# A change to a kernel

A Trainium2 kernel in raw Bass. Each change is traced through the code before it is run; then its result is given, and at the end why.

## The inputs

From the reference program:

~~~python
kernel_name = 'mk_gps_d2_gnn_r8_21a7ee'
~~~

The reference program's inputs, by name, type and shape:

~~~text
x: float32 [1250, 512]
src: int32 [20000]
dst: int32 [20000]
edge_attr_8: float32 [20000, 8]
L0_gnn_ln_g: float32 [512]
L0_gnn_ln_b: float32 [512]
L0_gnn_Wq: float32 [512, 512]
L0_gnn_bq: float32 [512]
L0_gnn_Wk: float32 [512, 512]
L0_gnn_bk: float32 [512]
L0_gnn_Wv: float32 [512, 512]
L0_gnn_bv: float32 [512]
L0_gnn_W1: float32 [512, 512]
L0_gnn_b1: float32 [512]
L0_gnn_W2: float32 [512, 512]
L0_gnn_b2: float32 [512]
L0_mix_Wqkv: float32 [1536, 512]
L0_mix_Wout: float32 [512, 512]
L0_mix_bout: float32 [512]
L0_ffn_Wg: float32 [512, 8]
L0_ffn_bg: float32 [8]
L0_ffn_W1: float32 [8, 512, 256]
L0_ffn_b1: float32 [8, 256]
L0_ffn_W2: float32 [8, 256, 512]
L0_ffn_b2: float32 [8, 512]
L1_gnn_W1l: float32 [512, 512]
L1_gnn_b1l: float32 [512]
L1_gnn_W1r: float32 [512, 512]
L1_gnn_W2l: float32 [512, 512]
L1_gnn_b2l: float32 [512]
L1_gnn_W2r: float32 [512, 512]
L1_gnn_ln1_w: float32 [512]
L1_gnn_ln1_b: float32 [512]
L1_gnn_ln2_w: float32 [512]
L1_gnn_ln2_b: float32 [512]
L1_mix_Wq: float32 [512, 512]
L1_mix_Wk: float32 [512, 512]
L1_mix_Wv: float32 [512, 512]
L1_mix_Wo: float32 [512, 512]
L1_mix_bo: float32 [512]
L1_mix_proj: float32 [266, 64]
L1_ffn_Wg: float32 [512, 16]
L1_ffn_bg: float32 [16]
L1_ffn_We: float32 [16, 512, 512]
L1_ffn_be: float32 [16, 512]
~~~

## The kernel

This version passes the check below. Parts that the changes do not touch are left out, as marked.

~~~python
from collections import namedtuple
from contextlib import ExitStack
import concourse.bass as bass
from concourse import mybir
import numpy as np
P = 128
N = 1250
D = 512
E = 20000
H = 8
HD = D // H
NT = 10
NP = NT * P
LAST = N - (NT - 1) * P
KC = D // P
GRP = [(0, 4), (4, 4), (8, 2)]
CH = [(0, 512), (512, 512), (1024, 256)]
EP = 125
ET = E // EP
ST = 176
TILES = 166
# ... lines 22 to 28 stand in the diff
BLOCKS = (2 * N + EXP0 * (P - 1)) // P
EXP1 = 16
SCALE = float(HD) ** -0.5
BIG = 1.0e30
LN_EPS = 1e-5
F32 = mybir.dt.float32
F32R = mybir.dt.float32r
BF16 = mybir.dt.bfloat16
F16 = mybir.dt.float16
I32 = mybir.dt.int32
# ... lines 39 to 42 left out
def constants():
    i = np.arange(P)
    c = np.zeros((P, 1056 + BITS), np.float32)
# ... lines 46 to 61 left out
    c[:, 1056:1056 + BITS] = 2.0 ** np.arange(BITS)
    return c, np.broadcast_to(np.arange(NP, dtype=np.float16), (P, NP)).copy()
class Build:
    def __init__(self, nc, a, out):
        self.nc, self.a, self.out, self.stage = nc, a, out, 0
        self.where = {}
    def over(self, name, new, shape, dt=F32, words=0):
        return self.nc.alloc_sbuf_tensor_at(f"s{self.stage}_{new}", shape, dt, offset=self.where[name] + 4 * words)
    def tools(self, ctx, sems):
        nc = self.nc
        self.stage = n = self.stage + 1
        def sb(name, shape, dt=F32):
            self.where[name] = -(-nc.sbuf_base // 32) * 32
            return ctx.enter_context(nc.sbuf_tensor(f"s{n}_{name}", shape, dt))
        ps = lambda name, shape, dt=F32: ctx.enter_context(nc.psum_tensor(f"s{n}_{name}", shape, dt))
        self.held = held = []
        ctx.callback(self.clear, held)
        s = namedtuple("Semaphores", sems)(*[self.semaphore(f"{n}_{self.stage}") for n in sems.split()])
        return sb, ps, s
# ... lines 81 to 84 left out
    def semaphore(self, name):
        self.held.append(self.nc.alloc_semaphore(name))
        return self.held[-1]
def chain(eng, sem):
    n = [0]
    def link(ins):
        n[0] += 1
        ins.then_inc(sem, 1)
        eng.wait_ge(sem, n[0])
# ... lines 94 to 129 left out
        last = nc.tensor.transpose(dst[:, t * P:(t + 1) * P], rows[:, t0 + t, c * P:(c + 1) * P], ident)
    fill.done(last)
class Norm:
# ... lines 133 to 135 left out
    def stats(self, link, rows, stats_sem):
# ... lines 137 to 156 left out
class RowNorm:
# ... lines 158 to 160 left out
    def stats(self, dve, link, rows, n):
# ... lines 162 to 177 left out
def row_chunks(w):
    return w.rearrange("(c p) n -> p c n", p=P)
def bcast(v, parts=P):
    return v.rearrange("(a n) -> a n", a=1).broadcast_to([parts, v.shape[0]])
def prepare(b, top):
    nc, a = b.nc, b.a
    psb, _, _ = b.tools(top, "")
    b.cst = psb("cst", [P, 1056 + BITS])
    b.iota_h = psb("iota_h", [P, NP], F16)
    b.starts = psb("starts", [1, 16], I32)
    b.steps = psb("steps", [1, TILES // BITS + 1], I32)
    b.cols = psb("cols", [P, 28])
    b.deg = psb("deg", [P, NT])
    b.few = psb("few", [1, 1], I32)
    b.R0 = psb("R0", [P, NT, D])
    b.xnT = psb("xnT", [P, KC, NP])
    b.rs = psb("rs", [P, NT])
    b.q_dram = nc.dram_tensor("q_dram", (NP, D), F32).ap()
    b.k_dram = nc.dram_tensor("k_dram", (NP, D), F32).ap()
    b.v_dram = nc.dram_tensor("v_dram", (NP, D), F32).ap()
    b.rec_dram = nc.dram_tensor("rec_dram", (P * ST, RW), F32).ap()
# ... lines 199 to 213 stand in the diff
        kv_out = [b.semaphore(f"kv_out{i}") for i in range(4)]
        WB = EP + 2 * LO
        oh = sb("oh", [P, ET, HI + LO], BF16)
# ... lines 217 to 222 stand in the diff
        hist_reg = sb("hist", [P, LO * ET], BF16)
        hist = hist_reg[:HI, :].rearrange("p (l t) -> p l t", l=LO)
        lnb = b.over("hist", "lnb", [P, KC, P])
        cum_reg = sb("cum", [P, LO * ET])
        cum = cum_reg[:HI, :].rearrange("p (l t) -> p l t", l=LO)
        w = [sb("w0", [P, KC, D]), cum_reg[:, 0:KC * D].rearrange("p (c n) -> p c n", c=KC)]
# ... lines 229 to 233 left out
        before = sb("before", [EP, EP], BF16)
        picks = [sb(f"pick{i}", [EP, 3, WB]) for i in range(2)]
        hilo = b.over("pick0", "hilo", [EP, 2, ET], I32)
        off = sb("off", [HI, 4])
        off_i = sb("off_i", [HI, 2], I32)
        place_f = sb("place_f", [EP, 12])
        pos = sb("pos", [EP, 3, 12], I32)
        bank = [ps(f"bank{i}", [P, D]) for i in range(8)]
        totals = bank[7]
        FULL = (NT - 1) * P
# ... lines 244 to 249 stand in the diff
        fills_after = lambda g: FILLS[2 * (g - 2):2 * (g - 1)] if g >= 2 else []
        block = ctx.enter_context(nc.Block())
        @block.sync
        def _(sp):
            sp.dma_start(ids_i[:, 0, :], a["src"].rearrange("(p t) -> p t", p=EP)).then_inc(s.ids_in, 16)
            sp.dma_start(cst[:, :], a["c_cst"]).then_inc(s.cst_in, 16)
            sp.dma_start(ids_i[:, 1, :], a["dst"].rearrange("(p t) -> p t", p=EP)).then_inc(s.ids_in, 16)
            sp.dma_start(b.R0[:, 0:NT - 1, :], a["x"][0:FULL].rearrange("(t p) d -> p t d", p=P)).then_inc(s.x_in, 16)
            sp.wait_ge(s.zeroed, 1)
            sp.dma_start(b.R0[0:LAST, NT - 1, :], a["x"][FULL:N]).then_inc(s.x_in, 16)
            sp.dma_start(b.cols[:, :], a["c_cols"]).then_inc(s.gb_in, 16)
            sp.wait_ge(s.pad_ready, 1)
            for j in range(4):
                sp.dma_start(b.rec_dram.rearrange("(p t) w -> p t w", p=P)[:, j * ST // 4:(j + 1) * ST // 4, :],
                             pad[:, :, :]).then_inc(s.pad_out, 16)
            sp.dma_start(rec[:, :, 4:RW], a["edge_attr_8"].rearrange("(p t) h -> p t h", p=EP)).then_inc(s.ew_in, 16)
            sp.dma_start(w[0][:, :, :], row_chunks(a[PROJ[0][0]])).then_inc(w_in[0], 16)
            sp.dma_start(bias[:, 0, :], bcast(a[PROJ[0][1]])).then_inc(w_in[0], 16)
            sp.dma_start(b.iota_h[:, :], a["c_iota"]).then_inc(s.iota_in, 16)
# ... lines 269 to 274 stand in the diff
                    sp.wait_ge(s.kv_sb, n + 1)
                    sp.dma_start(PROJ[i][2][j * P:(j + 1) * P, :], kvs[:, n % 4, :]).then_inc(kv_out[n % 4], 16)
            for i in range(4):
                sp.wait_ge(kv_out[i], 16 * len(range(i, 2 * NT, 4)))
            sp.wait_ge(s.iota_in, 16)
        @block.gpsimd
        def _(pool):
            nc.gpsimd.memset(pad[:, :, :], 0.0).then_inc(s.zero_in, 1)
            pool.wait_ge(s.zero_in, 1)
            nc.gpsimd.memset(ohT[64:HI + LO, :, EP:WB], 0.0).then_inc(s.zero_in, 1)
# ... lines 285 to 289 left out
            pool.wait_ge(s.ew_in, 16)
            pool.wait_ge(s.pad_out, 64)
            for t in range(SORTED_EARLY):
                if t % 12 == 0:
                    pool.wait_ge(s.ids, t // 12 + 1)
                nc.gpsimd.indirect_dma_start(
                    out=b.rec_dram, out_offset=bass.IndirectOffsetOnAxis(ap=rowid[:, t:t + 1], axis=0),
                    in_=rec[:, t, :], in_offset=None).then_inc(b.scattered, 16)
        @block.scalar
        def _(act):
            n = [0]
            def take():
                n[0] += 1
                act.wait_ge(s.tp, n[0])
                return bank[(n[0] - 1) % 4]
            for k in range(HISTS):
                src = take()
                nc.scalar.activation(hist[:, :, 32 * k:32 * k + 32], src[:HI, :].rearrange("p (t l) -> p l t", t=32),
                                     ACT.Copy).then_inc(s.tp_free, 1)
            act.wait_ge(s.stats, 1)
            nc.scalar.activation(ln[:, 0, :], ln[:, 0, :], ACT.Sqrt).then_inc(s.roots, 1)
            for g in range(TURNS):
                src = take()
                nc.scalar.activation(ohT[:, 8 * g:8 * g + 8, 0:EP],
                                     src[:, :].bitcast(BF16)[:HI + LO, :].rearrange("p (t e) -> p t e", t=8)[:, :, 0:EP],
                                     ACT.Copy).then_inc(s.tp_free, 1)
            act.wait_ge(s.stats, 2)
            nc.scalar.activation(ln[:, 3, :], ln[:, 3, :], ACT.Sqrt).then_inc(s.root2, 1)
            act.wait_ge(s.scaled, 1)
            act.wait_ge(s.pad_out, 64)
            for t in range(NT):
                nc.scalar.activation(xn[:, t, :], b.R0[:, t, :], ACT.Identity, scale=ln[:, 1, t:t + 1],
                                     bias=ln[:, 2, t:t + 1]).then_inc(s.xn, 1)
            act.wait_ge(s.gb_in, 16)
            for t0, nt in GRP:
                for c in range(KC):
# ... lines 326 to 328 left out
                    nc.scalar.activation(b.xnT[:, c, cols], src[:, 0:nt * P], ACT.Copy).then_inc(s.tp_free, 1)
        @block.vector
        def _(dve):
            link = chain(dve, s.chain_v)
            v = nc.vector
            v.memset(b.R0[96:P, NT - 1, :], 0.0).then_inc(s.zeroed, 1)
            dve.wait_ge(s.ids_in, 32)
            v.tensor_scalar(hilo[:, 0, :], ids_i[:, 0, :], 4, None, ALU.logical_shift_right)
            link(v.tensor_scalar(hilo[:, 1, :], ids_i[:, 0, :], LO - 1, None, ALU.bitwise_and))
            dve.wait_ge(s.cst_in, 16)
            QT = ET // 4
            for part in range(4):
                t = slice(part * QT, (part + 1) * QT)
                v.tensor_tensor(oh[:EP, t, 0:HI], hilo[:, 0, t].unsqueeze(2).broadcast_to([EP, QT, HI]),
                                cst[:EP, 256:256 + HI].unsqueeze(1).broadcast_to([EP, QT, HI]), ALU.is_equal)
                v.tensor_tensor(oh[:EP, t, HI:], hilo[:, 1, t].unsqueeze(2).broadcast_to([EP, QT, LO]),
                                cst[:EP, 256 + HI:256 + HI + LO].unsqueeze(1).broadcast_to([EP, QT, LO]),
                                ALU.is_equal).then_inc(s.onehot, 1)
            v.tensor_copy(identb[:, :], ident).then_inc(s.consts, 1)
            v.tensor_scalar(before[:, :], cst[:EP, 128:128 + EP], cst[:EP, 603:604], None, ALU.is_lt)
            dve.wait_ge(s.x_in, 32)
            for t in range(NT):
                last = v.bn_stats(st[:, t, :], b.R0[:, t, :])
# ... lines 352 to 355 left out
            v.tensor_scalar_add(ln[:, 0, :], mv[:, :, 1], LN_EPS).then_inc(s.stats, 1)
            dve.wait_ge(s.tp_free, HISTS)
            link(v.tensor_tensor_scan(cum.rearrange("p l t -> p (l t)"), hist.rearrange("p l t -> p (l t)"),
                                      hist.rearrange("p l t -> p (l t)"), 0.0, ALU.add, ALU.max))
            link(v.tensor_copy(off[:, 0:1], cum[:, LO - 1, ET - 1:ET]))
            v.engine_nop().then_inc(s.counted, 1)
            dve.wait_ge(s.roots, 1)
# ... lines 363 to 365 left out
            v.engine_nop().then_inc(s.scaled, 1)
# ... lines 367 to 381 left out
            v.tensor_copy(rec[:, :, 2].bitcast(I32), ids_i[:, 1, :])
            v.tensor_copy(rec[:, :, 3], ids_i[:, 0, :])
            link(v.tensor_scalar(hilo[:, 0, :], ids_i[:, 0, :], P - 1, None, ALU.bitwise_and))
            link(v.tensor_copy(rec[:, :, 0], hilo[:, 0, :]))
            v.engine_nop().then_inc(s.rec_ready, 1)
            n = [0]
            def place(g):
                t0 = 12 * g
                nt = sum(k for _, k in GROUPS[g])
                for t, k in GROUPS[g]:
                    src = bank[4 + n[0] % 4][:EP, 0:k * WB].rearrange("p (t e) -> p t e", t=k)
# ... lines 393 to 395 left out
                    v.scalar_tensor_tensor(out=pick[:, 0:k, 0:EP], in0=src[:, :, 0:EP], scalar=1.5,
                                           in1=before[:, :].unsqueeze(1).broadcast_to([EP, k, EP]), op0=ALU.is_ge, op1=ALU.mult)
                    v.tensor_tensor(pick[:, 0:k, EP:WB].rearrange("p t (i l) -> p t i l", i=2),
                                    src[:, :, EP:WB].rearrange("p t (i l) -> p t i l", i=2),
                                    oh[:EP, t:t + k, HI:].unsqueeze(2).broadcast_to([EP, k, 2, LO]), ALU.mult).then_inc(s.mm_free, 1)
# ... lines 401 to 408 left out
            def project(i, t):
# ... lines 410 to 412 left out
                if t < 0:
                    dve.wait_ge(w_in[i], 32)
# ... lines 415 to 425 left out
            link(v.tensor_tensor(ln[:, 3, :], mv[:, :, 1], ln[:, 1, :], ALU.mult))
            link(v.tensor_tensor(ln[:, 3, :], ln[:, 3, :], ln[:, 1, :], ALU.mult))
            link(v.tensor_scalar_add(ln[:, 3, :], ln[:, 3, :], LN_EPS))
            v.engine_nop().then_inc(s.stats, 1)
            place(1)
            dve.wait_ge(s.gb_in, 16)
# ... lines 432 to 438 stand in the diff
                place(g)
                for i, t in fills_after(g):
                    project(i, t)
        @block.tensor
        def _(pe):
            n, m = [0], [0]
            def take():
                n[0] += 1
                if n[0] > 4:
                    pe.wait_ge(s.tp_free, n[0] - 4)
# ... lines 449 to 454 left out
            for k in range(HISTS):
                dst = take()
                for i in range(32):
                    t = 32 * k + i
                    if t % (ET // 4) == 0:
                        pe.wait_ge(s.onehot, 1 + t // (ET // 4))
                    last = nc.tensor.matmul(dst[:HI, i * LO:(i + 1) * LO], oh[:EP, t, 0:HI], oh[:EP, t, HI:], start=True, stop=True)
                last.then_inc(s.tp, 1)
            pe.wait_ge(s.consts, 1)
            for g in range(TURNS):
                dst = take()
                for i in range(8):
                    last = nc.tensor.transpose(dst[:, :].bitcast(BF16)[:HI + LO, i * P:i * P + EP], oh[:EP, 8 * g + i, :],
                                               identb[:EP, :EP])
                last.then_inc(s.tp, 1)
# ... lines 470 to 477 left out
            pe.wait_ge(s.tp_free, n[0])
            pe.wait_ge(s.based, 1)
            def places(g):
                for t0, k in GROUPS[g]:
                    dst = fill()
                    for i in range(k):
                        last = nc.tensor.matmul(dst[:EP, i * WB:(i + 1) * WB], ohT[:, t0 + i, 0:EP], ohT[:, t0 + i, :],
# ... lines 485 to 488 left out
            for t0, nt in GRP:
                pe.wait_ge(s.xn, t0 + nt)
                for c in range(KC):
                    dst = take()
                    for t in range(nt):
                        last = nc.tensor.transpose(dst[:, t * P:(t + 1) * P], xn[:, t0 + t, c * P:(c + 1) * P], ident)
                    last.then_inc(s.tp, 1)
            for g in range(2, len(GROUPS)):
                places(g)
                if g == 2:
                    pe.wait_ge(s.lnb, 1)
                    pe.wait_ge(s.tp_free, n[0])
                for i, t in fills_after(g):
                    if t < 0:
                        pe.wait_ge(w_in[i], 32)
                    dst = fill()
                    for c in range(KC):
                        last = nc.tensor.matmul(dst[:, :], lnb[:, c, :] if t < 0 else xgT[:, c, t * P:(t + 1) * P], w[i][:, c, :],
                                                start=(c == 0), stop=(c == KC - 1))
                    last.then_inc(s.mm, 1)
def linear_attention(b, top):
    nc, a, cst = b.nc, b.a, b.cst
    ident = cst[:, 0:128]
# ... lines 512 to 522 stand in the diff
        qT = sb("qT", [P, KC, NP])
        nmax = sb("nmax", [P, KC])
# ... lines 525 to 549 stand in the diff
                sp.dma_start(deg_dram[i].rearrange("(h l) -> h l", l=LB), deg_hl[i * HB:(i + 1) * HB, i * LB:(i + 1) * LB]
                             ).then_inc(s.deg_out, 16)
            sp.wait_ge(s.deg_out, 48)
# ... lines 553 to 560 stand in the diff
        def _(pool):
            for t in range(SORTED_EARLY, ET):
                nc.gpsimd.indirect_dma_start(
                    out=b.rec_dram, out_offset=bass.IndirectOffsetOnAxis(ap=b.rowid[:, t:t + 1], axis=0),
                    in_=b.rec[:, t, :], in_offset=None).then_inc(b.scattered, 16)
            pool.wait_ge(b.scattered, 16 * ET)
        @block.tensor
        def _(pe):
            na, nd = [0], [0]
            def fill_a():
                n = na[0]
                na[0] += 1
                if n >= 4:
                    pe.wait_ge(s.fa_free, n - 3)
                return bank[n % 4]
# ... lines 576 to 581 stand in the diff
                    pe.wait_ge(s.fd_free, n - 3)
                return bank[4 + n % 4]
            def rows(dst, wi, t, sem):
                for c in range(KC):
                    last = nc.tensor.matmul(dst[:, :], b.xnT[:, c, t * P:(t + 1) * P], w[wi][:, c, :], start=(c == 0), stop=(c == KC - 1))
                last.then_inc(sem, 1)
            pe.wait_ge(w_in[1], 16)
            for m in range(KC):
                for c0, cw in CH:
# ... lines 591 to 594 left out
                    last.then_inc(s.fa, 1)
            pe.wait_ge(s.dst_oh, 1)
            for t, k in THREES:
                last = nc.tensor.matmul(bank[7][:k * HB, 0:k * LB], oh_hi[:EP, t * HB:(t + k) * HB],
                                        oh_lo[:EP, t:t + k, :], start=(t == 0), stop=(k < 3), skip_group_check=True)
            last.then_inc(s.dst_ps, 1)
            pe.wait_ge(w_in[0], 16)
            pe.wait_ge(w_in[2], 16)
            for t in range(NT):
                rows(fill_d(), 0, t, s.fd)
                rows(fill_a(), 2, t, s.fa)
            for m in range(KC):
                pe.wait_ge(s.kexp, m + 1)
                for t0, nt in GRP:
                    dst = fill_a()
                    for t in range(nt):
                        last = nc.tensor.transpose(dst[:, t * P:(t + 1) * P], kT[:, m, (t0 + t) * P:(t0 + t + 1) * P], ident)
                    last.then_inc(s.fa, 1)
            for t0, nt in GRP:
                pe.wait_ge(s.qn, t0 + nt)
                for m in range(KC):
# ... lines 616 to 618 left out
                    last.then_inc(s.fa, 1)
            pe.wait_ge(s.v_in, NT)
            pe.wait_ge(s.krow, 3 * KC)
            for m in range(KC):
# ... lines 623 to 626 left out
                last.then_inc(s.fd, 1)
            pe.wait_ge(s.qT_in, 3 * KC)
            for m in range(KC):
                pe.wait_ge(s.ctx_in, m + 1)
                for c0, cw in CH:
                    dst = fill_a()
                    nc.tensor.matmul(dst[:, 0:cw], cx[:, m, :], qT[:, m, c0:c0 + cw], start=True, stop=True).then_inc(s.fa, 1)
# ... lines 634 to 636 left out
        def _(act):
            n = [0]
            def empty(out, shape, sem):
                act.wait_ge(s.fa, n[0] + 1)
# ... lines 641 to 646 left out
            for m in range(KC):
                for c0, cw in CH:
                    empty(kT[:, m, c0:c0 + cw], cw, None)
            for m in range(KC):
                act.wait_ge(s.kmax, m + 1)
                nc.scalar.activation(kT[:, m, 0:N], kT[:, m, 0:N], ACT.Exp, bias=nmax[:, m:m + 1],
# ... lines 653 to 659 left out
            for m in range(KC):
                for t0, nt in GRP:
# ... lines 662 to 664 left out
            for t0, nt in GRP:
# ... lines 666 to 669 left out
            for m in range(KC):
                for c0, cw in CH:
                    empty(b.xnT[:, m, c0:c0 + cw], cw, None)
            act.wait_ge(s.fa_free, n[0])
        @block.vector
        def _(dve):
# ... lines 676 to 684 stand in the diff
            link(nc.vector.tensor_reduce(steps[:, WORDS * BITS:], by_word, AX.X, ALU.add))
            nc.vector.tensor_copy(b.steps[:, :], steps[:, WORDS * BITS:])
            nc.vector.tensor_tensor(oh_hi[:EP, :].rearrange("p (t h) -> p t h", h=HB), hilo[:, 0, :].unsqueeze(2).broadcast_to([EP, ET, HB]),
                                    cst[:EP, 128:128 + HB].unsqueeze(1).broadcast_to([EP, ET, HB]), ALU.is_equal)
            nc.vector.tensor_tensor(oh_lo[:EP, :, :], hilo[:, 1, :].unsqueeze(2).broadcast_to([EP, ET, LB]),
                                    cst[:EP, 128:128 + LB].unsqueeze(1).broadcast_to([EP, ET, LB]),
                                    ALU.is_equal).then_inc(s.dst_oh, 1)
            for m in range(KC):
                dve.wait_ge(s.fa_free, 3 * (m + 1))
                nc.vector.memset(kT[:, m, N:NP], 0.0)
                nc.vector.tensor_reduce(nmax[:, m:m + 1], kT[:, m, 0:N], AX.X, ALU.max, negate=True).then_inc(s.kmax, 1)
            heads = lambda x: x.rearrange("p (h d) -> p h d", h=H)
            each = lambda x: x.unsqueeze(2).broadcast_to([P, H, HD])
# ... lines 698 to 704 left out
            for t in range(NT):
                dve.wait_ge(s.fd, t + 1)
# ... lines 707 to 716 left out
            for m in range(KC):
                dve.wait_ge(s.fd, NT + m + 1)
                nc.vector.scalar_tensor_tensor(out=cx[:, m, :], in0=bank[4 + (NT + m) % 4][:, 0:P], scalar=rsum[:, m:m + 1],
# ... lines 720 to 727 left out
    b.sort.close()
def groups_of(b, pe):
    at = pe.alloc_register()
    pe.reg_mov(at, 0)
    for t in range(TILES):
        if t:
            pe.reg_add(at, at, (b.words[t // BITS] >> (t % BITS)) & 1)
        yield t, pe.snap(at, min_val=0, max_val=NT - 1)
    pe.free_register(at)
def edge_scores(b, top):
    nc, a = b.nc, b.a
    psb, _, _ = b.tools(top, "")
    b.AT = psb("AT", [P, NT, NP], F32R)
    b.AT_dram = nc.dram_tensor("AT_dram", (P, NT, NP), F32).ap()
    b.vals = psb("vals", [P, NT, D])
    b.den = psb("den", [P, NT, 3 * H])
    b.fold = top.enter_context(ExitStack())
    psb, _, _ = b.tools(b.fold, "")
    b.w12 = psb("w12", [P, KC, D])
    b.b12 = psb("b12", [P, D])
    b.mid = top.enter_context(ExitStack())
    psb, _, _ = b.tools(b.mid, "")
    b.recs = psb("recs", [P, ST, RW])
    b.W = psb("W", [P, ST, H])
    b.identb = psb("identb", [P, P], BF16)
    b.w12_in = b.semaphore("w12_in")
    b.w1T, b.w2 = b.over("AT", "w1T", [P, KC, D], F32, KC * NP), b.over("AT", "w2", [P, KC, D], F32, KC * (NP + D))
    with ExitStack() as ctx:
        sb, ps, s = b.tools(ctx, "loaded loaded1 qh ql identb zeroed ids idsT dist away ohT qe prod red wv_in vs vs_free v_sb")
        KB = 8
        arrived = [b.semaphore(f"k_in{i}") for i in range(KB)]
        qh, ql = sb("qh", [P, NT, D], F32R), sb("ql", [P, NT, D], F32R)
        q_rows = b.q_rows
# ... lines 761 to 765 left out
        v_out = [b.semaphore(f"v_out{i}") for i in range(2)]
        wv = b.over("AT", "wv", [P, KC, D], F32, KC * NP)
        bv = b.over("vals", "bv", [P, D], F32, KB // 2 * D)
        vrow = b.over("vals", "vrow", [P, 2, D], F32, (KB // 2 + 1) * D)
        psV = [ps(f"psV{i}", [P, D]) for i in range(2)]
        V_FROM, V_EVERY = 12, 3
        xgT = b.xgT
        psD = [ps(f"psD{i}", [P, D]) for i in range(2)]
        psQ = [ps(f"psQ{i}", [P, D]) for i in range(4)]
# ... lines 775 to 777 left out
        block = ctx.enter_context(nc.Block())
        @block.sync
        def _(sp):
# ... lines 781 to 783 left out
            sp.dma_start(wv[:, :, :], row_chunks(a["L0_gnn_Wv"])).then_inc(s.wv_in, 16)
            sp.dma_start(bv[:, :], bcast(a["L0_gnn_bv"])).then_inc(s.wv_in, 16)
            sp.wait_ge(s.ql, NT)
            sp.dma_start(b.w2[:, :, :], row_chunks(a["L0_gnn_W2"])).then_inc(b.w12_in, 16)
# ... lines 788 to 791 left out
            sp.dma_start(b.w1T[:, :, :], row_chunks(a["L0_gnn_W1T"])).then_inc(b.w12_in, 16)
# ... lines 793 to 795 left out
        def _(pool):
            pool.wait_ge(s.loaded, 16)
            for t in range(TILES):
# ... lines 799 to 802 left out
                nc.gpsimd.indirect_dma_start(out=kbuf[t % KB][:, :], out_offset=None, in_=b.k_dram,
                                             in_offset=bass.IndirectOffsetOnAxis(ap=recs[:, t, 2:3].bitcast(I32), axis=0)
                                             ).then_inc(arrived[t % KB], 16)
        @block.scalar
        def _(act):
# ... lines 808 to 815 left out
            for j in range(NT):
                nc.scalar.activation(qh[:, j, :], q_rows[:, j, :], ACT.Copy).then_inc(s.qh, 1)
            act.wait_ge(s.zeroed, 1)
# ... lines 819 to 824 left out
        def _(dve):
            nc.vector.tensor_copy(b.identb[:, :], cst[:, 0:128]).then_inc(s.identb, 1)
            nc.vector.memset(idsT[1][:, :], 0.0).then_inc(s.zeroed, 1)
            nc.vector.memset(W[:, TILES:ST, :], 0.0)
            for j in range(NT):
                dve.wait_ge(s.qh, j + 1)
                nc.vector.tensor_tensor(ql[:, j, :], q_rows[:, j, :], qh[:, j, :], ALU.subtract).then_inc(s.ql, 1)
# ... lines 832 to 903 left out
def edge_softmax(b, top):
    nc, cst = b.nc, b.cst
    G = ST // 16
    with ExitStack() as ctx:
        sb, ps, s = b.tools(ctx, "c srep_s tpw tps evac ends sel selc carried squared minus back spread tb fin less fw fw_free row1")
# ... lines 909 to 924 left out
        bank = [ps(f"sb{i}", [P, D]) for i in range(8)]
# ... lines 926 to 936 left out
        def _(dve):
            link = chain(dve, s.c)
            v = nc.vector
            v.tensor_copy(srep[:, :, :, :], recs[:, 0:ST, 3].rearrange("p (t g) -> p g t", t=16).unsqueeze(2).broadcast_to([P, G, H, 16])).then_inc(s.srep_s, 1)
# ... lines 941 to 996 left out
        def _(pool):
            nc.gpsimd.tensor_copy(b1[:, :, :], b.cols[:, 8:8 + KC].unsqueeze(2).broadcast_to([P, KC, P])).then_inc(s.row1, 1)
# ... lines 999 to 1064 left out
def edge_sums(b, top):
    nc = b.nc
    with ExitStack() as ctx:
        sb, ps, s = b.tools(ctx, "zeroed made0 made1 oh0 oh1 used ready kept counts rounded stored split cv")
        VB = 8
        arrived = [b.semaphore(f"v_in{i}") for i in range(VB)]
# ... lines 1071 to 1100 left out
        def _(dve):
            link = chain(dve, s.cv)
            nc.vector.memset(zeros[:, :], 0.0).then_inc(s.zeroed, 1)
# ... lines 1104 to 1111 left out
            for t in range(TILES):
# ... lines 1113 to 1119 left out
                nc.vector.tensor_scalar(ohf[i][:, :], b.cst[:, 128:256], recs[:, t, 0:1], None, ALU.is_equal).then_inc(oh_s[i], 1)
                dve.wait_ge(arrived[t % VB], 16 * (t // VB + 1))
                nc.vector.tensor_tensor(vw[i][:, :].rearrange("p (h d) -> p h d", h=H),
                                        vbuf[t % VB][:, :].rearrange("p (h d) -> p h d", h=H),
                                        W[:, t, :].unsqueeze(2).broadcast_to([P, H, HD]), ALU.mult).then_inc(made[i], 1)
# ... lines 1125 to 1138 left out
        def _(act):
# ... lines 1140 to 1143 left out
            act.wait_ge(s.zeroed, 1)
# ... lines 1145 to 1169 left out
def expert_in(sp, b, e):
    sp.dma_start(b.wall[:, e, 0:2 * D].rearrange("p (c n) -> p c n", c=KC), row_chunks(b.a["L0_ffn_W1"][e])).then_inc(b.wall_in, 16)
    sp.dma_start(b.wall[:, e, 2 * D:4 * D].rearrange("p (c n) -> p c n", c=2), row_chunks(b.a["L0_ffn_W2"][e])).then_inc(b.wall_in, 16)
# ... lines 1173 to 1175 left out
def block_in(nc, b, k, out, x_in):
    nc.gpsimd.indirect_dma_start(out=out, out_offset=None, in_=b.x_rows,
                                 in_offset=bass.IndirectOffsetOnAxis(ap=b.rows[:, k:k + 1], axis=0)).then_inc(x_in[k % 4], 16)
def attention_out(b, top):
# ... lines 1180 to 1182 left out
    psb, _, _ = b.tools(b.route, "")
# ... lines 1184 to 1188 left out
    b.wall_in = b.semaphore("wall_in")
    with ExitStack() as ctx:
        sb, ps, s = b.tools(ctx, "fa fa_free fd fd_free fv fv_half fv_free lg lg_free pf pf_free b_in listed routed g_in normed biased stats sd scaled xf cv cp "
                                "consts expd shifted sums hot inv rows stored kept w12h w12l woh wol wo_used mixh mixl vTl")
        EARLY = 4
        wo_in = [b.semaphore(f"wo_in{c}") for c in range(KC)]
# ... lines 1195 to 1229 left out
        bank = [ps(f"bank{i}", [P, D]) for i in range(8)]
        _, _, z = b.tools(ctx, "xt xts hid hb gel ht hts sec ysb wl_in")
        XB, YB = 4, 3
        x_in = [b.semaphore(f"x_in{i}") for i in range(XB)]
        y_out = [b.semaphore(f"y_out{i}") for i in range(YB)]
        over = lambda name, shape, words: b.over("xnT", name, shape, F32, words)
# ... lines 1236 to 1244 left out
        vals, R0, mixT = b.vals, b.R0, b.xnT
# ... lines 1246 to 1249 left out
        def _(sp):
# ... lines 1251 to 1254 left out
            sp.dma_start(wg[:, :, :], row_chunks(a["L0_ffn_Wg"])).then_inc(s.g_in, 16)
# ... lines 1256 to 1260 left out
            for t in range(NT):
                if t == NT - 1:
                    sp.wait_ge(s.fd, NT)
# ... lines 1264 to 1267 left out
            for k in range(BLOCKS):
                sp.wait_ge(z.ysb, k + 1)
                sp.dma_start(y_slots[k * P:(k + 1) * P, :], y[k % YB][:, :]).then_inc(y_out[k % YB], 16)
                if k == 2:
                    sp.wait_ge(s.routed, 1)
                    sp.dma_start(b.wl[:, :, :], row_chunks(a["L1_gnn_W1lT"])).then_inc(z.wl_in, 16)
# ... lines 1274 to 1279 left out
        def _(pool):
# ... lines 1281 to 1291 left out
            def biased(t):
                nc.gpsimd.tensor_tensor(R0[:, t, :], R0[:, t, :], bias[:, 0, :], ALU.add).then_inc(s.biased, 1)
# ... lines 1294 to 1307 left out
        def _(dve):
# ... lines 1309 to 1311 left out
            def weigh(t):
                v.tensor_tensor(vals[:, t, :].rearrange("p (h d) -> p h d", h=H), vals[:, t, :].rearrange("p (h d) -> p h d", h=H),
                                rden[:, t, :].unsqueeze(2).broadcast_to([P, H, HD]), ALU.mult).then_inc(s.normed, 1)
# ... lines 1315 to 1330 left out
            def low(t):
                src = turned_v.take()
                if t >= 2:
                    dve.wait_ge(s.fd, t - 1)
# ... lines 1335 to 1429 left out
            v.tensor_tensor(in_block[:, :, :], wide(hi[:, 1, :], 2 * NT, NB), iota[:, 0:NB].unsqueeze(1).broadcast_to([P, 2 * NT, NB]),
                            ALU.is_equal).then_inc(s.hot, 1)
# ... lines 1432 to 1479 left out
        def _(act):
            turned_v = Emptier(act, bank[0:2], s.fv, s.fv_half)
            full = Emptier(act, bank[2:3], s.fa, s.fa_free)
            def high(t):
                src = turned_v.take()
                if t >= 2:
                    act.wait_ge(s.fd, t - 1)
# ... lines 1487 to 1494 left out
            for t in range(NT + 1):
                if t:
                    norm.apply(act, vals[:, t - 1, :], R0[:, t - 1, :], t - 1).then_inc(s.xf, 1)
# ... lines 1498 to 1532 left out
        def _(pe):
            fv = Filler(pe, bank[0:2], s.fv, s.fv_free)
            fa = Filler(pe, bank[2:3], s.fa, s.fa_free)
            fd = Filler(pe, bank[3:5], s.fd, s.fd_free)
# ... lines 1537 to 1597 left out
            def turn_x(k):
                pe.wait_ge(x_in[k % XB], 16 * (k // XB + 1))
# ... lines 1600 to 1645 left out
def sage(b, top):
    nc, a, cst = b.nc, b.a, b.cst
    ident = cst[:, 0:128]
    with ExitStack() as ctx:
        sb, ps, s = b.tools(ctx, "fa fa_free fy fy_half fy_free fd fd_free stats sd scaled xn z_in hn hw hb h1 cv  "
                                "mid at_in w_in b_in lnv_in x3a wv_in wk_in whi wll wrl xf xlo x_out xh xl wvh wvl wkh wkl fv fv_free b2_in c24 cbt cbs b_hi b_st bb bbs acc")
        sb("w_reg", [P, 5 * D])
# ... lines 1653 to 1662 left out
        xT_in = [b.semaphore(f"xT_in{i}") for i in range(len(CH))]
# ... lines 1664 to 1666 left out
        bank = [ps(f"bank{i}", [P, D]) for i in range(8)]
        R0, xn, xnT, AT = b.R0, b.vals, b.xnT, b.AT
        GB = 4
        g_in = [b.semaphore(f"g_in{i}") for i in range(GB)]
# ... lines 1671 to 1694 left out
        def _(sp):
# ... lines 1696 to 1700 left out
            for i in range(2):
                if i:
# ... lines 1703 to 1706 left out
                    sp.dma_start(wl[:, :, :], row_chunks(a["L1_gnn_W2lT"])).then_inc(s.w_in, 16)
                    for c in range(KC):
                        sp.dma_start(wr[c], a["L1_gnn_W2rT"][c * P:(c + 1) * P, :]).then_inc(s.w_in, 16)
# ... lines 1710 to 1716 left out
            sp.wait_ge(s.fd, 3 * NT)
            sp.dma_start(wv[:, :, :], row_chunks(a["L1_mix_Wv"])).then_inc(s.wv_in, 16)
# ... lines 1719 to 1722 left out
            sp.wait_ge(s.fd, 4 * NT)
            sp.dma_start(wk[:, :, :], row_chunks(a["L1_mix_Wk"])).then_inc(s.wk_in, 16)
        @block.tensor
        def _(pe):
            fa = Filler(pe, bank[:2], s.fa, s.fa_free)
            fy = Filler(pe, bank[2:4], s.fy, s.fy_free)
            fd = Filler(pe, bank[4:6], s.fd, s.fd_free)
# ... lines 1730 to 1745 left out
            def turn(layer, t):
                pe.wait_ge((s.xn, s.h1)[layer], t + 1)
# ... lines 1748 to 1798 left out
        def _(act):
            fa = Emptier(act, bank[:2], s.fa, s.fa_free)
# ... lines 1801 to 1804 left out
            def h_in(t):
# ... lines 1806 to 1809 left out
                act.wait_ge(s.fd, 2 * NT + t - 1 if t >= 2 else NT)
# ... lines 1811 to 1822 left out
            for t in range(NT + 2):
                if t < NT:
                    norm.root(act, t)
                    norm.apply(act, xn[:, t, :], R0[:, t, :], t).then_inc(s.xn, 1)
# ... lines 1827 to 1829 left out
            for layer, rows in ((0, h), (1, xn)):
# ... lines 1831 to 1837 left out
                for t in range(NT + 1):
# ... lines 1839 to 1842 left out
                    if layer == 0 and 2 <= t < 2 + KC:
                        act.wait_ge(s.w_in, 16 * (KC + 1))
# ... lines 1845 to 1867 left out
        def _(dve):
# ... lines 1869 to 1871 left out
            fd = Emptier(dve, bank[4:6], s.fd, s.fd_free)
# ... lines 1873 to 1882 left out
            def h_low(t):
                dve.wait_ge(s.fa_free, NT + t + 1)
                if t >= 2:
                    dve.wait_ge(s.fd, 2 * NT + t - 1)
                v.tensor_tensor(xlo[t % 2][:, :, :], xf[:, :, :], xhi[t % 2][:, :, :], ALU.subtract).then_inc(s.xlo, 1)
            def y_low_and_z(layer, t):
# ... lines 1889 to 1894 left out
                dve.wait_ge(s.fd_free, fd.n)
                dve.sem_inc(s.z_in, 1)
            def expert_sums(t):
# ... lines 1898 to 1906 left out
                v.tensor_tensor(R0[:, t, :], R0[:, t, :], bank[6 + t % 2][:, :], ALU.add).then_inc(s.bbs, 1)
# ... lines 1908 to 1952 left out
        def _(pool):
# ... lines 1954 to 1974 left out
            for t in range(NT):
                pool.wait_ge(s.h1, t + 1)
                nc.gpsimd.tensor_tensor(R0[:, t, :], R0[:, t, :], h[:, t, :], ALU.add).then_inc(s.mid, 1)
            pool.wait_ge(s.lnv_in, 64)
            for t in range(NT + 1):
                if t < NT:
                    biased(1, t)
                if t:
                    pool.wait_ge(s.hb, NT + t)
                    pool.wait_ge(s.mid, t)
                    nc.gpsimd.tensor_tensor(R0[:, t - 1, :], R0[:, t - 1, :], xn[:, t - 1, :], ALU.add).then_inc(s.x3a, 1)
def performer(b, top):
# ... lines 1987 to 1991 left out
    with ExitStack() as ctx:
        sb, ps, s = b.tools(ctx, "w_in whs wls p_in p_zero ones_in bo biased cv "
# ... lines 1994 to 2009 left out
        cx = b.over("v_reg", "cx", [P, 36, HD])
# ... lines 2011 to 2026 left out
        we_in = [b.semaphore(f"we_in{c}") for c in range(KC)]
# ... lines 2028 to 2036 left out
        bank = [ps(f"bank{i}", [P, D]) for i in range(8)]
        R0 = b.R0
# ... lines 2039 to 2042 left out
        def _(sp):
# ... lines 2044 to 2047 left out
            for i in range(2):
                if i:
                    sp.wait_ge(s.wls, i)
                sp.dma_start(wst[:, :, :], row_chunks(a[W[i]])).then_inc(s.w_in, 16)
                if i == 0:
                    sp.dma_start(bo[:, :], bcast(a["L1_mix_bo"])).then_inc(s.bo, 16)
                    sp.dma_start(wg[:, :, :], row_chunks(a["L1_ffn_Wg"])).then_inc(s.g_in, 16)
# ... lines 2055 to 2067 left out
        def _(pool):
            g = nc.gpsimd
            g.memset(pj[:, :, :], 0.0).then_inc(s.p_zero, 1)
            def split(i):
                pool.wait_ge(s.w_in, 16 * (i + 1))
# ... lines 2073 to 2076 left out
            for t in range(NT):
                g.tensor_tensor(R0[:, t, :], R0[:, t, :], bo[:, :], ALU.add).then_inc(s.biased, 1)
            pool.wait_ge(s.used, 2 * NT)
            split(0)
            for k, (t0, nt, h) in enumerate(GH):
                for t in range(nt):
                    if t == 0:
                        pool.wait_ge(s.rden, k + 1)
                    g.tensor_scalar(eq[k % 3][:, t, :], eq[k % 3][:, t, :], EPS, rd[:, t0 + t, h:h + 1], ALU.add,
                                    ALU.mult).then_inc(s.scaled, 1)
# ... lines 2087 to 2095 left out
        def _(pe):
# ... lines 2097 to 2183 left out
            for k in range(len(GH) + 3):
# ... lines 2185 to 2196 left out
                if 2 <= k < len(GH) + 2:
                    t0, nt, h = GH[k - 2]
                    nq += nt
                    pe.wait_ge(s.scaled, nq)
# ... lines 2201 to 2237 left out
        def _(act):
# ... lines 2239 to 2295 left out
            for t in range(NT + 3):
                if t < NT:
                    norm.root(act, t)
                if 1 <= t <= NT:
                    norm.apply(act, xf[:, t - 1, :], R0[:, t - 1, :], t - 1).then_inc(s.xf, 1)
# ... lines 2301 to 2455 left out
~~~

## The check

Each version is built for the chip and then run in the instruction-level simulator with its race detector on. The run must end, and the outputs must be finite and agree with the reference within bounds. A version can fail by a data race, a semaphore race, a deadlock, NaN or inf, wrong values, a read of memory that it has not written, or a refusal by the build. The simulator fills memory that was never written with NaN and refuses most reads of bytes that still belong to an earlier tile.

## Change 1, to the kernel above

~~~diff
--- before.py
+++ after.py
@@ -22,7 +22,7 @@
 BITS = 24
 RW = 12
 HI, LO = 80, 16
-SORTED_EARLY = 76
+SORTED_EARLY = 78
 M = 266
 MC = [(0, 128), (128, 128), (256, 10)]
 EXP0, HID0 = 8, 256
@@ -199,15 +199,15 @@
     cst = b.cst
     ident = cst[:, 0:128]
     b.sort = top.enter_context(ExitStack())
-    psb, _, so = b.tools(b.sort, "scattered")
-    b.scattered = so.scattered
+    psb, _, so = b.tools(b.sort, "scattered mixk_in")
+    b.scattered, b.mixk_in = so.scattered, so.mixk_in
     psb("xg_reg", [P, KC * NP])
     b.xgT = xgT = b.over("xg_reg", "xgT", [P, KC, NP])
     b.rec = rec = psb("rec", [EP, ET, RW])
     b.rowid = rowid = psb("rowid", [EP, ET], I32)
     b.ids_i = ids_i = psb("ids_i", [EP, 2, ET], I32)
     with ExitStack() as ctx:
-        sb, ps, s = b.tools(ctx, "cst_in iota_in x_in ids_in ew_in gb_in zeroed stats roots root2 scaled xn tp tp_free onehot "
+        sb, ps, s = b.tools(ctx, "cst_in iota_in x_in ids_in ew_in gb_in zeroed stats roots root2 scaled xn tp tp_free onehot xn_read "
                                 "chain_v counted offs_ps based pairs mm mm_free ids rec_ready pad_ready zero_in "
                                 "pad_out kv_sb consts lnb")
         w_in = [b.semaphore(f"w_in{i}") for i in range(2)]
@@ -217,6 +217,8 @@
         xn_reg = sb("xn_rows", [P, NT * D])
         xn = xn_reg[:, :].rearrange("p (t d) -> p t d", t=NT)
         kvs = xn_reg[:, 0:4 * D].rearrange("p (j d) -> p j d", j=4)
+        mixk = b.over("xn_rows", "mixk", [P, KC, D], F32, 4 * D)
+        b.mixk_at = b.where["xn_rows"] + 4 * 4 * D
         pad = b.over("xn_rows", "pad", [P, ST // 4, RW])
         ohT = sb("ohT", [HI + LO, ET, WB], BF16)
         base = [ohT[:HI, :, EP + i * LO:EP + (i + 1) * LO] for i in range(2)]
@@ -244,6 +246,7 @@
         PROJ = [("L0_gnn_Wk", "L0_gnn_bk", b.k_dram), ("L0_gnn_Wq", "L0_gnn_bq", b.q_dram)]
         MAGIC = 1.5 * 2.0 ** 23 * 256
         HISTS, TURNS = ET // 32, ET // 8
+        XN_READ = HISTS + TURNS + KC * len(GRP)
         THREES = [(t, min(3, ET - t)) for t in range(0, ET, 3)]
         GROUPS = [THREES[k:k + 4] for k in range(0, len(THREES), 4)]
         FILLS = [(i, t) for i in range(2) for t in range(-1, NT)]
@@ -269,6 +272,9 @@
             sp.wait_ge(s.based, 1)
             sp.dma_start(w[1][:, :, :], row_chunks(a[PROJ[1][0]])).then_inc(w_in[1], 16)
             sp.dma_start(bias[:, 1, :], bcast(a[PROJ[1][1]])).then_inc(w_in[1], 16)
+            sp.wait_ge(s.xn_read, 1)
+            sp.wait_ge(s.tp_free, XN_READ)
+            sp.dma_start(mixk[:, :, :], row_chunks(a["L0_mix_WqkvT"])[:, :, D:2 * D]).then_inc(b.mixk_in, 16)
             for i in range(2):
                 for j in range(NT):
                     n = i * NT + j
@@ -432,7 +438,8 @@
             v.tensor_copy(lnb[:, :, :], b.cols[:, KC:2 * KC].unsqueeze(2).broadcast_to([P, KC, P])).then_inc(s.lnb, 1)
             for t in range(NT):
                 dve.wait_ge(s.xn, t + 1)
-                v.tensor_tensor(b.R0[:, t, :], b.R0[:, t, :], xn[:, t, :], ALU.add)
+                last = v.tensor_tensor(b.R0[:, t, :], b.R0[:, t, :], xn[:, t, :], ALU.add)
+            last.then_inc(s.xn_read, 1)
             dve.wait_ge(s.root2, 1)
             link(v.reciprocal(b.rs[:, :], ln[:, 3, :]))
             for g in range(2, len(GROUPS)):
@@ -512,11 +519,13 @@
     with ExitStack() as ctx:
         sb, ps, s = b.tools(ctx, "fa fa_free fd fd_free kmax kexp qsub qexp qn v_in krow qT_in ctx_in cv ca "
                                 "dst_oh dst_ps dst_sb deg_out deg_in degmax q_in")
-        w_in = [b.semaphore(f"mw_in{i}") for i in range(3)]
+        w_in = [b.semaphore("mw_in0"), b.mixk_in, b.semaphore("mw_in2")]
+        kT = sb("kT", [P, KC, NP])
+        cx = sb("cx", [P, KC, P])
         sb("w_reg", [P, 3 * KC * D])
-        w = [b.over("w_reg", f"w{i}", [P, KC, D], F32, i * KC * D) for i in range(3)]
-        b.q_rows = b.over("w_reg", "q_rows", [P, NT, D])
-        kT = sb("kT", [P, KC, NP])
+        w = [b.over("w_reg", f"w{i}", [P, KC, D], F32, k * KC * D) for i, k in ((0, 0), (1, 2), (2, 1))]
+        assert b.where["w_reg"] + 4 * 2 * KC * D == b.mixk_at
+        b.q_rows = b.over("kT", "q_rows", [P, NT, D])
         q = sb("q", [P, NT, D])
         v = sb("v", [P, NT, D])
         krow = sb("krow", [P, NT, D])
@@ -525,25 +534,24 @@
         ksum = sb("ksum", [P, KC])
         rsum = sb("rsum", [P, KC])
         hm = sb("hm", [P, NT, 3, H])
-        cx = sb("cx", [P, KC, P])
         HB, LB = 40, 32
         oh_hi = b.over("krow", "dst_hi", [P, ET * HB], BF16)
         oh_lo = b.over("krow", "dst_lo", [P, ET, LB], BF16, ET * HB // 2)
-        hilo = sb("hilo", [EP, 2, ET], I32)
         deg_hl = sb("deg_hl", [3 * HB, 3 * LB])
         deg3 = sb("deg3", [P, 3, NT])
         degm = sb("degm", [P, 2])
         WORDS = TILES // BITS + 1
-        begin = sb("begin", [1, NT - 1])
         step = b.over("q", "step", [1, WORDS * BITS, NT - 1])
         steps = sb("steps_f", [1, WORDS * BITS + WORDS])
         deg_dram = nc.dram_tensor("deg_dram", (3, NP), F32).ap()
         THREES = [(t, min(3, ET - t)) for t in range(0, ET, 3)]
         bank = [ps(f"bank{i}", [P, D]) for i in range(8)]
+        hilo = bank[6][:EP, 0:2 * ET].bitcast(I32).rearrange("p (i t) -> p i t", i=2)
+        begin = bank[6][0:1, 2 * ET:2 * ET + NT - 1]
         block = ctx.enter_context(nc.Block())
         @block.sync
         def _(sp):
-            for i in (1, 0, 2):
+            for i in (0, 2):
                 sp.dma_start(w[i][:, :, :], row_chunks(a["L0_mix_WqkvT"])[:, :, i * D:(i + 1) * D]).then_inc(w_in[i], 16)
             sp.wait_ge(s.dst_sb, 1)
             for i in range(3):
@@ -553,8 +561,7 @@
             with nc.allow_non_contiguous_dma("node degrees, one word each"):
                 for i in range(3):
                     sp.dma_start(deg3[:, i, :], deg_dram[i].rearrange("(t p) -> p t", p=P)).then_inc(s.deg_in, 16)
-            sp.wait_ge(s.fd, NT)
-            sp.wait_ge(s.fa, 3 * KC + NT)
+            sp.wait_ge(s.fa, 3 * KC + NT + 3 * KC)
             sp.dma_start(b.q_rows[:, :, :], b.q_dram.rearrange("(t p) d -> p t d", p=P)).then_inc(s.q_in, 16)
             sp.wait_ge(s.q_in, 16)
         @block.gpsimd
@@ -576,6 +583,8 @@
             def fill_d():
                 n = nd[0]
                 nd[0] += 1
+                if n == 2:
+                    pe.wait_ge(s.dst_oh, 1)
                 if n == 3:
                     pe.wait_ge(s.dst_sb, 1)
                 if n >= 4:
@@ -676,9 +685,9 @@
             link = chain(dve, s.cv)
             nc.vector.tensor_scalar(hilo[:, 0, :], b.ids_i[:, 1, :], 5, None, ALU.logical_shift_right)
             link(nc.vector.tensor_scalar(hilo[:, 1, :], b.ids_i[:, 1, :], LB - 1, None, ALU.bitwise_and))
-            link(nc.vector.tensor_copy(begin[:, :], b.starts[0:1, 1:NT]))
+            link(nc.vector.tensor_copy(begin, b.starts[0:1, 1:NT]))
             link(nc.vector.tensor_tensor(step[:, :, :], b.iota_h[0:1, 0:WORDS * BITS].unsqueeze(2).broadcast_to([1, WORDS * BITS, NT - 1]),
-                                         begin[:, :].unsqueeze(1).broadcast_to([1, WORDS * BITS, NT - 1]), ALU.is_equal))
+                                         begin.unsqueeze(1).broadcast_to([1, WORDS * BITS, NT - 1]), ALU.is_equal))
             link(nc.vector.tensor_reduce(steps[:, 0:WORDS * BITS], step[:, :, :], AX.X, ALU.add))
             by_word = steps[:, 0:WORDS * BITS].rearrange("p (w i) -> p w i", w=WORDS)
             link(nc.vector.tensor_tensor(by_word, by_word, cst[0:1, 1056:1056 + BITS].unsqueeze(1).broadcast_to([1, WORDS, BITS]), ALU.mult))
~~~

### Trace

1. Hunks, in order.
 - `SORTED_EARLY` goes from 76 to 78.
 - The `b.sort` tools gain semaphore `mixk_in`, and the stage tools gain `xn_read`.
 - `mixk` is an overlay of `xn_rows` at word 4*D, and `b.mixk_at` keeps its byte address.
 - `XN_READ` is a new count on `tp_free`.
 - SP gets two waits and one weight load before the k/q stores.
 - The DVE loop adding `xn` into `R0` increments `xn_read` on its last trip.
 - In `linear_attention`, `w_in[1]` becomes `b.mixk_in`. `kT`, `cx` and `w_reg` are reordered, the w1/w2 slots swap, and `q_rows` moves over `kT`.
 - `hilo` and `begin` move into PSUM bank 6.
 - The loads for w1 go, the wait before the `q_rows` load changes, `fill_d` gains a wait, and `begin[:, :]` becomes `begin`.

2. `SORTED_EARLY = 78`. ET = 160, and GROUPS hold 12 tiles each but for the last. The pool loop waits `s.ids` for `t // 12 + 1` at t = 0, 12, ..., 72. Tiles 76 and 77 are in group 6, covered by the wait for 7 at t = 72. The second stage runs `range(SORTED_EARLY, ET)`, which is 78 to 159, so 78 + 82 = 160 scatters and the total stays `16 * ET`. Closed.

3. Place of `mixk`. One weight block is KC*D = 2048 words, or 8192 bytes. `xn_rows` has 5120 words; `mixk` takes words 2048 to 4095, which are rows t = 4 to 7. `kvs` takes words 0 to 2047. `pad` takes 44*12 = 528 words. So the later `kvs` writes do not touch `mixk`, and `pad` is older data that ACT already waits out with `act.wait_ge(s.pad_out, 64)`. Lines 229 to 233 are left out; no printed name there overlays rows 4 to 7.

4. Does the load overwrite rows still being read? The writer of `xn` is ACT. The readers are the PE transposes (`xn[:, t0 + t, ...]`) and the DVE add. For DVE, `last.then_inc(s.xn_read, 1)` sits on trip t = 9 of a queue that the Trainium skill's PSUM page calls strict FIFO, and that trip also waited for `s.xn` 10. For PE, `XN_READ` = 160//32 + 160//8 + 4*3 = 5 + 20 + 12 = 37. ACT's printed takes are exactly those three loops, one `tp_free` each, and each waits `s.tp` on the matching matmuls or transposes. So `tp_free` 37 follows the last transpose. Both waits precede the DMA on SP. Closed on the printed lines.

5. Can the new SP waits hang? At that point SP has already issued ids, x, cols, pad, edge attributes, both weights and iota. The DVE loop comes after `place(1)`; PE does `places` for the early groups and then the transposes before `places(2)`. ACT needs `scaled`, `pad_out` and `gb_in`, all earlier. The first `kv_sb` increment comes from `project`, which runs after the add loop, so no engine needs a later SP store before 37 and `xn_read` arrive. `last` is reassigned on every trip, so no stale instruction is incremented. Closed.

6. Lifetime across the stage. SP does not wait for `mixk_in` in stage 1. Its semaphore belongs to `b.sort`, as `scattered` does, and is held until `b.sort.close()` at the end of `linear_attention`. PE waits `pe.wait_ge(w_in[1], 16)` before its first matmul on w1, and the semaphore receives only this one 16. The printed stage-1 code never waits on it.

7. Does the assert hold, and who else owns those bytes? Let B be the base after `b.sort`. In stage 1, `oh` is 160*96*2 = 30720 bytes, so `xn_rows` is at B+30720 and `mixk` at B+38912. In stage 2, `kT` is 4*1280*4 = 20480 and `cx` 4*128*4 = 2048, so `w_reg` is at B+22528. Slot 2 is 16384 further, B+38912. These are equal, and all sizes are multiples of 32. w0 lies at B+22528 to B+30720, the tail of `oh`. w2 lies at B+30720 to B+38912, exactly `kvs`, whose stores SP waited out through `kv_out`. Nothing declared in stage 2 covers B+38912 to B+47104 except w1. The bytes are written as `mixk` and read as `w1`: same shape, same layout, source slice `D:2 * D` as before. Closed.

8. `q_rows` over `kT`. Its size is 10*512*4 = 20480, the size of `kT`. The old `w_reg` was the first allocation, at B; `kT` is now first, also at B, so the absolute address is unchanged. For `edge_scores`, `b.sort` holds 20480 + 7680 + 640 + 1280 = 30080 bytes, so `q_rows` spans bytes 30080 to 50560 of the later `AT`. `wv` covers 20480 to 28672 and does not touch it. `w2` does reach it, but loads after `s.ql` NT. Closed.

9. Is `kT` dead when `q_rows` lands? SP waits for fa at 12 + 10 + 12 = 34. PE's `fill_a` order is 12 k projections, 10 v rows, then 12 `kT` transposes with `last.then_inc(s.fa, 1)`. The tensor engine page says matmuls complete in program order, so 34 means all transposes have read `kT`. ACT's Exp precedes them through `kexp`; the DVE memset and max precede Exp through `kmax`. The dropped `s.fd` wait protected w0, which this load no longer covers. No printed later line reads `kT`. PE does not wait on `q_in`, so reaching 34 does not depend on this load. Closed.

10. `hilo` and `begin` in bank 6. `hilo` is words 0 to 319, `begin` words 320 to 328, below 512. DVE writes int32 and fp32, both 4-byte, which the PSUM page requires. The reads pair PSUM `hilo` with SBUF `cst`, and SBUF `b.iota_h` with PSUM `begin`: one PSUM tensor input each, within that page's limit of one. `link` waits order writes before reads. No DMA or pool instruction printed touches them.

11. Bank conflict on bank 6? Before `s.dst_oh`, PE's first 12 fills use `bank[n % 4]`, banks 0 to 3. It then runs `pe.wait_ge(s.dst_oh, 1)` ahead of the bank 7 counts. The increment is on the `oh_lo` instruction, the last reader of `hilo`; `begin` was read earlier on the same engine. `fill_d` reaches bank 6 at n = 2, later still, and repeats the wait. Its matmuls start with `start=(c == 0)`, so leftover integers are overwritten. Closed.

12. Space and names. Stage 2 loses the SBUF `hilo` and `begin`; stage 1 gains only overlays. `hilo` is built after `bank` exists, and both are access patterns that take slicing, `unsqueeze` and `broadcast_to`.

13. Weighing. No fault was found. The riskiest access is the `mixk` load into live `xn` rows and across the stage boundary. It is closed by `sp.wait_ge(s.xn_read, 1)` with `sp.wait_ge(s.tp_free, XN_READ)` on one side, and `pe.wait_ge(w_in[1], 16)` on the other. The remaining doubt is in left-out lines. The forecast is a pass.

Verdict before the run: it passes the check (chance of passing: 87 in 100).

### Result

The version read memory that it had not written, or went out of bounds.

~~~text
RuntimeError: Attempt to read data for sbuf tensor s4_w1_1830 (id: 47) accessed memory that's potentially conflicting with
  - s3_mixk_50 (line 69, 
~~~

## Trying a fix

The message, cut after `(line 69,`, refuses a read through `s4_w1_1830` of bytes held by `s3_mixk_50`. In stage 3 SP loads the weights through `mixk`. The new list in `linear_attention` then builds `w1` as a second tensor on those bytes, and the change drops the load that used to write `w1`. The assert proves only that the addresses agree. Nothing writes `w1` before the tensor engine, past `pe.wait_ge(w_in[1], 16)`, reads it, so the bytes still belong to `mixk`. A repair has to read through the tensor that was written. `b.q_rows` already works so: written in `linear_attention`, read in `edge_scores` through one handle. Restoring the load would undo the early load. `hilo` and `begin` are views of `bank[6]` itself, and `q_rows` has its own load, so neither repeats the slip.

~~~diff
--- before.py
+++ after.py
@@ -218,5 +218,5 @@
         xn = xn_reg[:, :].rearrange("p (t d) -> p t d", t=NT)
         kvs = xn_reg[:, 0:4 * D].rearrange("p (j d) -> p j d", j=4)
-        mixk = b.over("xn_rows", "mixk", [P, KC, D], F32, 4 * D)
+        b.mixk = mixk = b.over("xn_rows", "mixk", [P, KC, D], F32, 4 * D)
         b.mixk_at = b.where["xn_rows"] + 4 * 4 * D
         pad = b.over("xn_rows", "pad", [P, ST // 4, RW])
@@ -524,5 +524,5 @@
         cx = sb("cx", [P, KC, P])
         sb("w_reg", [P, 3 * KC * D])
-        w = [b.over("w_reg", f"w{i}", [P, KC, D], F32, k * KC * D) for i, k in ((0, 0), (1, 2), (2, 1))]
+        w = [b.over("w_reg", "w0", [P, KC, D]), b.mixk, b.over("w_reg", "w2", [P, KC, D], F32, KC * D)]
         assert b.where["w_reg"] + 4 * 2 * KC * D == b.mixk_at
         b.q_rows = b.over("kT", "q_rows", [P, NT, D])
~~~

Load and matmuls now name one tensor, so the read finds its own bytes. The third slot of `w_reg` stays reserved and the assert still ties it to the address of `mixk`; no size, count or wait changes. `w0` and `w2` keep their places and their own loads. The remaining risk is a second fault that the refusal hid, such as in the `q_rows` reuse of `kT` or the integers in bank 6. The handle outliving its stage has the precedent of `b.q_rows`, so a pass is likely. Chance of passing: 84 in 100.

The patched version passed the check.

The run confirms that reading through `b.mixk` satisfies the check, and that no further fault shows in the simulator; the patched version was not run on a chip. The patch only quiets the check: the load, addresses, waits and matmuls stay the same. It gives up nothing of the change. The cause names the tensor engine as the reader, but the matmul lines that read `w[1]` are left out, so that is likely rather than shown.

## Why change 1 failed

The rule comes from the stated check: most reads are refused while the bytes still belong to an earlier tile. Equal addresses do not transfer ownership; a write through the new tensor does. Before the change, `for i in (1, 0, 2):` loaded `w1` through its own handle in the stage that reads it.

Only the checker objects: by the code the bytes, shape and layout agree, and PE waits for the full 16, which the Trainium skill's DMA page says means the data has landed. The failing version on a chip was not run.

The trace in hindsight. Step 7 went wrong. It wrote "The bytes are written as `mixk` and read as `w1`: same shape, same layout" and closed on that. It stated the deciding fact and assumed that matching address, shape and layout were enough, although the printed check asks whose bytes they are. Two `b.over` calls, each reaching `alloc_sbuf_tensor_at` under its own name, make two tensors. Step 13 repeated the mistake by counting the stage boundary as closed by the semaphore wait, which orders the read but does not change the owner.

The address arithmetic in step 7 holds: B+22528 plus 16384 is B+38912, the address of `mixk`. The counts 37 in step 4 and 34 in step 9 also recount correctly. The patched version left all of these as they were and passed.

To carry over. When a load is moved into an earlier stage and its data is read through a new overlay at the same address, check that the reader uses the tensor that was written, or a view of it, or that something writes the data through the new overlay first; for most reads an equal address and a met semaphore do not satisfy this simulator.
